# A change to a kernel

A Trainium2 kernel in raw Bass. Each change is traced through the code before it is run; then its result is given, and at the end why.

## The inputs

The reference program's inputs, by name, type and shape:

~~~text
x: float32 [32, 64, 128]
ctx_1024: float32 [32, 64, 128]
mask_Bx1x1xS2_bk0: bool [32, 1, 1, 64]
L0_xattn_Wq: float32 [128, 128]
L0_xattn_Wk: float32 [128, 128]
L0_xattn_Wv: float32 [128, 128]
L0_xattn_Wo: float32 [128, 128]
L0_ffn_router_w: float32 [16, 128]
L0_ffn_router_bias: float32 [16]
L0_ffn_up_proj: float32 [16, 128, 64]
L0_ffn_gate_proj: float32 [16, 128, 64]
L0_ffn_down_proj: float32 [16, 64, 128]
L0_ffn_sh_gate: float32 [128, 128]
L0_ffn_sh_up: float32 [128, 128]
L0_ffn_sh_down: float32 [128, 128]
~~~

## The kernel

This version passes the check below. Parts that the changes do not touch are left out, as marked.

~~~python
from contextlib import ExitStack
import numpy as np
import concourse.bass as bass
from concourse import mybir
F32 = mybir.dt.float32
F32R = mybir.dt.float32r
BF16 = mybir.dt.bfloat16
U8 = mybir.dt.uint8
U32 = mybir.dt.uint32
ALU = mybir.AluOpType
ACT = mybir.ActivationFunctionType
AX_X = mybir.AxisListType.X
P = 128
BATCHES, S, D = 32, 64, 128
HEADS, DK = 16, 8
TOKENS = BATCHES * S
TILES = TOKENS // P
BPT = P // S
HG = HEADS // 2
ROWS = HG * DK
PAIRS = HEADS // 2
DV = DK + 1
PW = 32
EXPERTS, E_DIM = 16, 64
EPAIRS = EXPERTS // 2
UNITS = EPAIRS + 1
GT = 4
GROUPS = TILES // GT
GN = GT * P
PARTS = 3
LN_EPS = 1e-5
W_MOE = 3 * UNITS * P
W_UNIT = 3 * P
W_STEP = W_MOE // TILES
SCORE_SCALE = float(DK) ** 0.5
def build_program(nc, x, ctx_nat, ctx_t, mask_row, mask_col, w_att, router_bias, w_moe, consts, ident_bf,
                  expert_sel, out):
    stack = ExitStack()
    with stack:
        def sb(name, shape, dt=F32):
            return stack.enter_context(nc.sbuf_tensor(name, shape, dt))
        def sem(name):
            return stack.enter_context(nc.semaphore(name))
        consts_sb = sb("consts_sb", [P, P + HG + 2 + EXPERTS])
        ident_sb = consts_sb[:, 0:P]
# ... lines 46 to 48 left out
        identb_sb = sb("identb_sb", [P, P], BF16)
        bias_sb = sb("bias_sb", [P, EXPERTS])
        sel_sb = sb("sel_sb", [PARTS * EXPERTS, EPAIRS, P], BF16)
        w_att_sb = sb("w_att_sb", [P, 4 * D + EXPERTS])
        wq_sb, wk_sb, wv_sb, wo_sb = (w_att_sb[:, i * D:(i + 1) * D] for i in range(4))
        wr_sb = w_att_sb[:, 4 * D:]
        w_moe_sb = sb("w_moe_sb", [P, W_MOE])
        w_hi = sb("w_hi", [P, W_MOE], F32R)
        w_lo = sb("w_lo", [P, W_MOE], F32R)
# ... lines 58 to 62 left out
        xt2_hi = sb("xt2_hi", [P, TOKENS], F32R)
        xt2_lo = sb("xt2_lo", [P, TOKENS], F32R)
        comb_t = sb("comb_t", [PARTS * EXPERTS, TOKENS], BF16)
# ... lines 66 to 91 left out
        pvt_sb = sb("pvt_sb", [P, 2 * P])
# ... lines 93 to 96 left out
        att = [sb(f"att{p}", [P, HEADS, DK]) for p in range(2)]
        att_t = [sb(f"att_t{p}", [P, P]) for p in range(2)]
# ... lines 99 to 104 left out
        xn2 = [sb(f"xn2_{p}", [P, D]) for p in range(2)]
        xt2 = [sb(f"xt2_{p}", [P, P]) for p in range(2)]
# ... lines 107 to 115 left out
        comb3 = sb("comb3", [P, TILES // 2, PARTS, EXPERTS], BF16)
# ... lines 117 to 122 left out
        banks = [stack.enter_context(nc.psum_tensor(f"bank{i}", [P, GN], F32)) for i in range(8)]
# ... lines 124 to 156 left out
        s_q_sb = sem("s_q_sb")
        s_k = sem("s_k")
        s_k_sb = sem("s_k_sb")
# ... lines 160 to 168 left out
        s_pvt_sb = sem("s_pvt_sb")
        s_pv = sem("s_pv")
        s_vwide = sem("s_vwide")
        s_iden = sem("s_iden")
        s_att = sem("s_att")
        s_at = sem("s_at")
        s_at_sb = sem("s_at_sb")
        s_wo = sem("s_wo")
        s_x1 = sem("s_x1")
# ... lines 178 to 183 left out
        s_xn2 = sem("s_xn2")
        s_xt2 = sem("s_xt2")
        s_xt2_hi = sem("s_xt2_hi")
        s_xt2_lo = sem("s_xt2_lo")
        s_w_hi = sem("s_w_hi")
        s_w_lo = sem("s_w_lo")
        s_logit = sem("s_logit")
        s_logit_sb = sem("s_logit_sb")
# ... lines 192 to 198 left out
        s_ct = sem("s_ct")
        s_ct_sb = sem("s_ct_sb")
        s_gate = sem("s_gate")
        s_up = sem("s_up")
        s_cb = sem("s_cb")
        s_sig = sem("s_sig")
        s_hid_u = sem("s_hid_u")
# ... lines 206 to 216 left out
        xt_ps, cmix_ps, v_ps, q_ps, k_ps = banks[0:5]
        count_ps = banks[7]
        score_ps = banks[5:7]
        pt_ps = [banks[7], banks[0]]
        pvt_ps = banks[1][:, 0:2 * P]
        pv_ps = banks[1][:, 2 * P:]
        at_ps = banks[2]
        wo_ps = banks[3]
        tail_ps = banks[4]
        gate_ps = banks[5:7]
        up_ps = [banks[7], banks[0]]
        cb_ps = banks[1:3]
        moe_ps = banks[3]
        yt_ps = banks[4]
        def bank_bf16(bank):
            return bank[:, :].bitcast(BF16)
        def paired_loop(eng, first, last, step):
            assert (last - first) % 2 == 0
            with eng.Fori(0, (last - first) // 2) as i:
                for parity in range(2):
                    step(i * 2 + (first + parity), (first + parity) % 2)
        LEAD, TRAIL = -1, 3
        def peel(step, t):
            step(t, t % 2, lambda lag: 0 <= t - lag < TILES)
        def pipeline(eng, step, slot=None):
            start, end = TRAIL + 1, TILES - 2
            for t in range(LEAD + 1, start):
                peel(step, t)
            with eng.Fori(0, (end - start) // 2) as i:
                for parity in range(2):
                    step(i * 2 + (start + parity), (start + parity) % 2, lambda lag: True)
            for t in range(end, TILES + TRAIL):
                peel(step, t)
                if slot is not None and t >= TILES - 1:
                    slot(0, t - (TILES - 1))
        IN_TAIL = TRAIL + 1
        def expert_slots(eng, slot):
            for m in range(IN_TAIL, UNITS):
                slot(0, m)
            with eng.Fori(0, GROUPS - 1) as i:
                for m in range(UNITS):
                    slot(i + 1, m)
            for m in range(2):
                slot(GROUPS, m)
        def exists(g, m, back=0):
            n = g * UNITS + m - back if isinstance(g, int) else 0
            return 0 <= n < GROUPS * UNITS
        def back_to_buffer(m):
            return {0: 1, 1: 3}.get(m, 2)
        def wait_hid(eng, g, m):
            if m == 0:
                eng.wait_ge(s_hid_u, g * UNITS + 1)
            elif m > 0:
                eng.wait_ge(s_hid, g * EPAIRS + m)
            else:
                eng.wait_ge(s_hid, g * EPAIRS + (m + 1))
        def expert_weights(eng, ops, half, written):
            tiles = slice(half * TILES // 2, (half + 1) * TILES // 2)
            shape = [P, TILES // 2, EXPERTS]
            eng.wait_ge(s_w_top, half + 1)
            for k, dst in ((0, comb), (1, comb_b)):
                last = ops.tensor_tensor(dst[:, tiles, :], dst[:, tiles, :], w_top[:, tiles, k:k + 1].broadcast_to(shape),
                                         ALU.mult)
            last.then_inc(written, 1)
            eng.wait_ge(written, 1)
            ops.tensor_tensor(comb[:, tiles, :], comb[:, tiles, :], comb_b[:, tiles, :], ALU.add).then_inc(written, 1)
            eng.wait_ge(written, 2)
            if half == 1:
                eng.wait_ge(s_ct, 2)
            for part in range(PARTS - 1):
                ops.tensor_copy(comb3[:, :, part, :], comb[:, tiles, :]).then_inc(written, 1)
                eng.wait_ge(written, 3 + 2 * part)
                ops.tensor_tensor(comb[:, tiles, :], comb[:, tiles, :], comb3[:, :, part, :],
                                  ALU.subtract).then_inc(written, 1)
                eng.wait_ge(written, 4 + 2 * part)
            ops.tensor_copy(comb3[:, :, PARTS - 1, :], comb[:, tiles, :]).then_inc(s_comb3, 1)
        def w_slice(w, u, kind):
            c = (3 * u + kind) * P
            return w[:, c:c + P]
        block = stack.enter_context(nc.Block())
        @block.sync
        def _(sp):
            sp.dma_start(x_sb[:, 0:GT, :], x_view[:, 0:GT, :]).then_inc(s_x[0], 16)
            sp.dma_start(consts_sb[:, :], consts).then_inc(s_const, 16)
            for p in range(2):
                sp.dma_start(ctx_sb[p][:, :, :], ctx_view[:, p * GT:(p + 1) * GT, :]).then_inc(s_ctx[p], 16)
                sp.dma_start(ctxt_sb[p][:, :], ctx_t[:, p * GN:(p + 1) * GN]).then_inc(s_ctxt[p], 16)
                sp.dma_start(x_sb[:, (p + 1) * GT:(p + 2) * GT, :], x_view[:, (p + 1) * GT:(p + 2) * GT, :]).then_inc(s_x[p + 1], 16)
            sp.dma_start(x_sb[:, 3 * GT:, :], x_view[:, 3 * GT:, :]).then_inc(s_x[3], 16)
            for p in range(2):
                g = p + 2
                sp.wait_ge(s_ctxv, g - 1)
                sp.dma_start(ctx_sb[p][:, :, :], ctx_view[:, g * GT:(g + 1) * GT, :]).then_inc(s_ctx[p], 16)
                sp.wait_ge(s_v, g - 1)
                sp.dma_start(ctxt_sb[p][:, :], ctx_t[:, g * GN:(g + 1) * GN]).then_inc(s_ctxt[p], 16)
            sp.dma_start(w_moe_sb[:, :], w_moe).then_inc(s_wmoe, 16)
            sp.dma_start(sel_sb[:, :, :], expert_sel).then_inc(s_wmoe, 16)
            sp.dma_start(identb_sb[:, :], ident_bf).then_inc(s_wmoe, 16)
            def store(g, p):
                sp.wait_ge(s_y, g + 1)
                sp.dma_start(out_view[:, bass.ds(g * GT, GT), :], x_sb[:, bass.ds(g * GT, GT), :]).then_inc(s_out[p], 16)
            paired_loop(sp, 0, GROUPS, store)
            for p in range(2):
                sp.wait_ge(s_out[p], 16 * GROUPS // 2)
        @block.gpsimd
        def _(pool):
# ... lines 323 to 330 left out
            def rstd1_of(g):
                p = g % 2
                pool.wait_ge(s_mv1, g + 1)
                nc.gpsimd.tensor_tensor(veps1[p][:, :], mv1[p][:, :, 1], eps_sb[:, :], ALU.add).then_inc(s_veps1, 1)
                pool.wait_ge(s_veps1, g + 1)
                nc.gpsimd.tensor_tensor(rstd1[p][:, :], veps1[p][:, :], neg_half[:, :], ALU.pow).then_inc(s_rstd1, 1)
            def mix_of(g):
                mix = mix_all[:, g * GT:(g + 1) * GT, :]
                blk = mix.rearrange("p t (b s) -> p (t b) s", b=BPT)
                pool.wait_ge(s_mrow, g + 1)
                nc.gpsimd.tensor_tensor(
                    blk, blk,
                    inv_half[:, g * GT * BPT:(g + 1) * GT * BPT].rearrange("p (b o) -> p b o", o=1)
                    .broadcast_to([P, GT * BPT, S]), ALU.mult).then_inc(s_mean, 1)
                pool.wait_ge(s_mean, g + 1)
                nc.gpsimd.tensor_tensor(mix, mix, ident_sb.rearrange("p (o s) -> p o s", o=1).broadcast_to([P, GT, P]),
                                        ALU.add).then_inc(s_mix, 1)
            def q_block(t, p, first):
                if not first:
                    pool.wait_ge(s_score[1], t - 1)
                nc.gpsimd.tensor_tensor(
                    q_blk[p][:, :, :, :],
                    q_all[:, bass.ds(t, 1), :, :].rearrange("p o g (c s) -> p (o g) c s", c=1).broadcast_to([P, 2, BPT, S]),
                    half_mask_sb.rearrange("p (o b e) -> p o b e", o=1, e=1).broadcast_to([P, 2, BPT, S]), ALU.mult)
            def k_blocks(t, p):
                for g in range(2):
                    last = nc.gpsimd.tensor_tensor(
                        k_blk[p][:, g, :, :],
                        k_all[:, bass.ds(t, 1), g, :].broadcast_to([P, HG, S]),
                        hmask_sb.rearrange("p (h o) -> p h o", o=1).broadcast_to([P, HG, S]), ALU.mult)
                last.then_inc(s_blk, 1)
# ... lines 362 to 374 left out
            k_blocks(1, 1)
            pool.wait_ge(s_q_sb, GROUPS)
            pool.wait_ge(s_k_sb, GROUPS)
            LOW_WEIGHTS = ((0, 1, 2), (3, 4), (5, 6), (7, 8))
            def low_weights(u):
                cols = slice(u * W_UNIT, (u + 1) * W_UNIT)
                pool.wait_ge(s_w_hi, min(TILES, -(-(u + 1) * W_UNIT // W_STEP)))
                nc.gpsimd.tensor_tensor(w_lo[:, cols], w_moe_sb[:, cols], w_hi[:, cols].bitcast(F32),
                                        ALU.subtract).then_inc(s_w_lo, 1)
            def step(t, p, on):
                if on(-2):
                    q_block(t + 2, p, first=False)
                if on(2):
                    pool.wait_ge(s_mv2, t - 1)
                    nc.gpsimd.tensor_tensor(veps2[p][:, :], mv2[p][:, 1:2], eps_sb[:, 0:1], ALU.add).then_inc(s_veps2, 1)
                    pool.wait_ge(s_veps2, t - 1)
                    nc.gpsimd.tensor_tensor(rstd2[p][:, :], veps2[p][:, :], neg_half[:, 0:1],
                                            ALU.pow).then_inc(s_rstd2, 1)
                    pool.wait_ge(s_rstd2, t - 1)
                    pool.wait_ge(s_nmean2, t - 1)
                    nc.gpsimd.tensor_tensor(bias2[p][:, :], neg_mean2[p][:, :], rstd2[p][:, :], ALU.mult).then_inc(s_bias2, 1)
                if on(-2):
                    k_blocks(t + 2, p)
                elif t - (TILES - 2) < len(LOW_WEIGHTS):
                    for u in LOW_WEIGHTS[t - (TILES - 2)]:
                        low_weights(u)
                if on(2):
                    cols = bass.ds((t - 2) * P, P)
                    pool.wait_ge(s_xt2_hi, t - 1)
                    nc.gpsimd.tensor_tensor(xt2_lo[:, cols], xt2[p][:, :], xt2_hi[:, cols].bitcast(F32),
                                            ALU.subtract).then_inc(s_xt2_lo, 1)
            pipeline(pool, step)
            expert_weights(pool, nc.gpsimd, 1, s_route[1])
        @block.scalar
        def _(act):
            act.dma_start(mcol8[:, :], mask_col).then_inc(s_mask_col, 16)
            act.dma_start(mrow8[:, :], mask_row.broadcast_to([P, TOKENS])).then_inc(s_mask_row, 16)
            act.dma_start(w_att_sb[:, :], w_att).then_inc(s_wproj, 16)
            act.dma_start(bias_sb[:, :], router_bias.broadcast_to([P, EXPERTS])).then_inc(s_wproj, 16)
            def mask_row_of(g):
                nc.scalar.copy(mix_all[:, g * GT:(g + 1) * GT, :].rearrange("p t k -> p (t k)"),
                               mrow8[:, g * GN:(g + 1) * GN]).then_inc(s_mrow, 1)
            act.wait_ge(s_mask_row, 16)
            mask_row_of(0)
            act.wait_ge(s_vcol, 1)
            def mask_ctx(g):
                act.wait_ge(s_ctx[g % 2], 16 * (g // 2 + 1))
                if g >= 2:
                    act.wait_ge(s_cmix, g - 1)
                for i in range(GT):
                    last = nc.scalar.mul(ctxv_sb[g % 2][:, i, :], ctx_sb[g % 2][:, i, :],
                                         valid_col[:, g * GT + i:g * GT + i + 1])
                last.then_inc(s_ctxv, 1)
            def project(g, p):
                act.wait_ge(s_xt, g + 1)
                nc.scalar.copy(xt_sb[p][:, :], xt_ps[:, :]).then_inc(s_xt_sb, 1)
                act.wait_ge(s_cmix, g + 1)
                nc.scalar.copy(cmix_sb[p][:, :], cmix_ps[:, :]).then_inc(s_cmix_sb, 1)
                if g + 1 < GROUPS:
                    mask_ctx(g + 1)
# ... lines 435 to 437 left out
                nc.scalar.copy(q_all[:, g * GT:(g + 1) * GT, :, :].rearrange("p t g s -> p g t s"),
                               q_ps[:, :].rearrange("p (g t s) -> p g t s", g=2, t=GT)).then_inc(s_q_sb, 1)
                act.wait_ge(s_k, g + 1)
                nc.scalar.copy(k_all[:, g * GT:(g + 1) * GT, :, :].rearrange("p t g s -> p g t s"),
                               k_ps[:, :].rearrange("p (g t s) -> p g t s", g=2, t=GT)).then_inc(s_k_sb, 1)
            mask_ctx(0)
            for g in range(1, GROUPS):
                mask_row_of(g)
            def step(t, p, on):
                q = 1 - p
                if isinstance(t, int) and t == TILES - 2:
                    tanh_of(0)
                if on(-1):
                    if isinstance(t, int) and t < 0:
                        act.wait_ge(s_vwide, 2)
                        act.wait_ge(s_vden, 2)
                        act.wait_ge(s_v_sb, 1)
                    elif isinstance(t, int) and t == 0:
                        act.wait_ge(s_v_sb, GROUPS)
                    nc.scalar.copy(v_blk[q][:, :, :, 0:2 * DV].rearrange("p b j w -> p (b j) w"),
                                   v_all[:, bass.ds(t + 1, 1), :, :, :, :].rearrange("p o b j e d -> p (o b j) (e d)"))\
                        .then_inc(s_vblk, 1)
                if on(0):
                    cols = bass.ds(t * W_STEP, W_STEP)
                    nc.scalar.copy(w_hi[:, cols], w_moe_sb[:, cols]).then_inc(s_w_hi, 1)
                def transposed(h):
                    act.wait_ge(s_pt[h], t + 1)
                    nc.scalar.copy(prob_t[p][:, h * GT:(h + 1) * GT, :],
                                   pt_ps[h][:, :].rearrange("p (j q) -> p j q", q=P)).then_inc(s_pt_sb[h], 1)
                def exponentials(g):
                    act.wait_ge(s_sub[g], t + 2)
                    nc.scalar.activation(prob[q][:, g * GN:(g + 1) * GN], prob[q][:, g * GN:(g + 1) * GN], ACT.Exp,
                                         scale=SCORE_SCALE).then_inc(s_exp[g], 1)
                if on(0):
                    transposed(0)
                if on(2):
                    act.wait_ge(s_bias2, t - 1)
                    nc.scalar.activation(xn2[p][:, :], x_sb[:, bass.ds(t - 2, 1), :].rearrange("p o d -> p (o d)"),
                                         ACT.Identity, scale=rstd2[p][:, :], bias=bias2[p][:, :]).then_inc(s_xn2, 1)
                if on(1):
                    act.wait_ge(s_at, t)
                    nc.scalar.copy(att_t[q][:, :], at_ps[:, 0:P]).then_inc(s_at_sb, 1)
                if on(0):
                    transposed(1)
                if on(2):
                    act.wait_ge(s_xt2, t - 1)
                    cols = bass.ds((t - 2) * P, P)
                    nc.scalar.copy(xt2[p][:, :], tail_ps[:, 0:P])
                    nc.scalar.copy(xt2_hi[:, cols], tail_ps[:, 0:P]).then_inc(s_xt2_hi, 1)
                if on(-1):
                    exponentials(0)
                if on(0):
                    act.wait_ge(s_pvt, t + 1)
                    nc.scalar.copy(pvt_sb[:, :], pvt_ps).then_inc(s_pvt_sb, 1)
                if on(-1):
                    exponentials(1)
            def tanh_of(half):
                tiles = slice(half * TILES // 2, (half + 1) * TILES // 2)
                act.wait_ge(s_top_f, (half + 1) * TILES // 2)
                nc.scalar.activation(half_tanh[:, tiles], gap[:, tiles], ACT.Tanh, scale=0.5).then_inc(s_tanh, 1)
            for g in range(GROUPS):
                project(g, g % 2)
            def slot(g, m):
                n, r = g * UNITS + m, m % 2
                if m == 2 and exists(g, m, back=UNITS):
                    act.wait_ge(s_down, g * UNITS)
                    nc.scalar.copy(moe_t[:, :], moe_ps[:, :]).then_inc(s_moe_sb, 1)
                if exists(g, m):
                    act.wait_ge(s_gate, n + 1)
                    if exists(g, m, back=2):
                        act.wait_ge(s_hid_u, n - back_to_buffer(m) + 1)
                    nc.scalar.activation(sig[r][:, :], gate_ps[r][:, :], ACT.Silu).then_inc(s_sig, 1)
                if isinstance(g, int) and (g, m) == (0, 1):
                    for k in range(2):
                        act.wait_ge(s_ct, k + 1)
                        nc.scalar.copy(comb_t[:, k * GN:(k + 1) * GN],
                                       bank_bf16(cb_ps[1 - k])[0:PARTS * EXPERTS, 0:GN]).then_inc(s_ct_sb, 1)
                if exists(g, m, back=1):
                    k = (m - 1) % 3
                    wait_hid(act, g, m - 1)
                    if exists(g, m, back=4):
                        act.wait_ge(s_down, n - 3)
                    nc.scalar.copy(hid_hi[k][:, :], hid[k][:, :]).then_inc(s_hid_hi, 1)
                if isinstance(g, int) and (g, m) == (0, UNITS - 1):
                    act.wait_ge(s_ct, 4)
                    nc.scalar.copy(comb_t[:, 2 * GN:4 * GN], bank_bf16(yt_ps)[0:PARTS * EXPERTS, 0:2 * GN])\
                        .then_inc(s_ct_sb, 1)
            act.wait_ge(s_wmoe, 48)
            pipeline(act, step, slot)
            tanh_of(1)
            expert_slots(act, slot)
            act.wait_ge(s_down, GROUPS * UNITS)
            nc.scalar.copy(moe_t[:, :], moe_ps[:, :]).then_inc(s_moe_sb, 1)
        @block.vector
        def _(dve):
            def norm1(g, p):
                dve.wait_ge(s_x[g], 16)
                for i in range(GT):
                    nc.vector.bn_stats(stats1[p][:, i, :], x_sb[:, g * GT + i, :]).then_inc(s_stat1, 1)
                dve.wait_ge(s_stat1, (g + 1) * GT)
                for i in range(GT):
                    last = nc.vector.bn_aggr(mv1[p][:, i, :], stats1[p][:, i, :])
                last.then_inc(s_mv1, 1)
            def scale1(g, p):
                dve.wait_ge(s_mv1, g + 1)
                dve.wait_ge(s_rstd1, g + 1)
                if g >= 2:
                    dve.wait_ge(s_xt, g - 1)
                for i in range(GT):
                    last = nc.vector.tensor_scalar(xn[p][:, i, :], x_sb[:, g * GT + i, :], mv1[p][:, i, 0:1],
                                                   rstd1[p][:, i:i + 1], ALU.subtract, ALU.mult)
                last.then_inc(s_xn, 1)
# ... lines 550 to 555 left out
            dve.wait_ge(s_nvalid, 1)
            nc.vector.tensor_scalar(n_valid[:, :], count_ps[:, 0:BATCHES], 1.0, None, ALU.max).then_inc(s_cnt, 1)
            nc.vector.tensor_scalar(none_valid[:, :], count_ps[:, 0:BATCHES], 0.0, None, ALU.is_equal).then_inc(s_cnt, 1)
            dve.wait_ge(s_cnt, 2)
            nc.vector.reciprocal(inv_valid[:, :], n_valid[:, :]).then_inc(s_cnt, 1)
# ... lines 561 to 575 left out
            def top_two(half):
                tiles = slice(half * TILES // 2, (half + 1) * TILES // 2)
                shape = [P, TILES // 2, EXPERTS]
                iota_bc = iota_sb.rearrange("p (o e) -> p o e", o=1).broadcast_to(shape)
                dve.wait_ge(s_top_f, (half + 1) * TILES // 2)
                for k, dst in ((0, comb), (1, comb_b)):
                    nc.vector.tensor_tensor(dst[:, tiles, :], iota_bc, top_f[:, tiles, k:k + 1].broadcast_to(shape),
                                            ALU.is_equal)
                dve.wait_ge(s_tanh, half + 1)
                for k, sign in ((0, -0.5), (1, 0.5)):
                    last = nc.vector.tensor_scalar(w_top[:, tiles, k], half_tanh[:, tiles], sign, 0.5, ALU.mult, ALU.add)
                last.then_inc(s_w_top, 1)
# ... lines 588 to 622 left out
                def row_max(g):
                    dve.wait_ge(s_score[g], t + 2)
                    nc.vector.tensor_reduce(smax[q][:, g * HG:(g + 1) * HG],
                                            score_ps[g][:, :].rearrange("p (h s) -> p h s", s=S), AX_X,
                                            ALU.max).then_inc(s_max[g], 1)
# ... lines 628 to 671 left out
            def result(g):
                rows = x_sb[:, bass.ds(g * GT, GT), :]
                dve.wait_ge(s_yt, g + 1)
                nc.vector.tensor_tensor(rows, yt_ps[:, :].rearrange("p (t d) -> p t d", d=D), rows,
                                        ALU.add).then_inc(s_y, 1)
            def slot(g, m):
                n, r, k = g * UNITS + m, m % 2, m % 3
                if exists(g, m):
                    dve.wait_ge(s_sig, n + 1)
                    dve.wait_ge(s_up, n + 1)
                    dst = hid_u[r] if m > 0 else hid[k]
                    nc.vector.tensor_tensor(dst[:, :], sig[r][:, :], up_ps[r][:, :], ALU.mult).then_inc(s_hid_u, 1)
                if exists(g, m, back=1):
                    kb = (m - 1) % 3
                    dve.wait_ge(s_hid_hi, n)
                    if exists(g, m, back=4):
                        dve.wait_ge(s_down, n - 3)
                    nc.vector.tensor_tensor(hid_lo[kb][:, :], hid[kb][:, :], hid_hi[kb][:, :].bitcast(F32),
                                            ALU.subtract).then_inc(s_hid_lo, 1)
                if exists(g, m) and m > 0:
                    dve.wait_ge(s_hid_u, n + 1)
                    dve.wait_ge(s_cb, g * EPAIRS + m)
                    nc.vector.tensor_tensor(hid[k][:, :], hid_u[r][:, :], cb_ps[r][:, :], ALU.mult).then_inc(s_hid, 1)
                if m == 3 and exists(g, m, back=UNITS):
                    result(g - 1)
            pipeline(dve, step, slot)
            top_two(1)
            expert_slots(dve, slot)
            result(GROUPS - 1)
        @block.tensor
        def _(pe):
            def keep_busy(products):
                for _ in range(products):
                    nc.tensor.matmul(score_ps[0][:, 0:P], half_sb[:, :], half_sb[:, :], start=True, stop=True)
# ... lines 706 to 708 left out
            nc.tensor.matmul(count_ps[:, 0:BATCHES], half_sb[:, :], valid_key[:, :], start=True,
                             stop=True).then_inc(s_nvalid, 1)
            keep_busy(6)
            pe.wait_ge(s_const, 16)
            def project(g, p, first=False):
                pe.wait_ge(s_xn, g + 1)
                if not first:
# ... lines 716 to 743 left out
                            last = nc.tensor.matmul(
                                dst[b * ROWS:(b + 1) * ROWS, hg * GT * S:(hg + 1) * GT * S],
                                w[:, hg * ROWS:(hg + 1) * ROWS],
                                src[p][:, :].rearrange("p (t b s) -> p t b s", b=BPT, s=S)[:, :, b, :],
                                start=True, stop=True)
                    last.then_inc(made, 1)
            def step(t, p, on):
                q = 1 - p
                once = isinstance(t, int)
                def transposes(h):
                    pe.wait_ge(s_exp[h], t + 1)
                    for j in range(GT):
                        c = (h * GT + j) * P
                        last = nc.tensor.transpose(pt_ps[h][:, j * P:(j + 1) * P], prob[p][:, c:c + P], ident_sb)
                    last.then_inc(s_pt[h], 1)
                def values(h):
                    pe.wait_ge(s_pt_sb[h], t + 1)
                    for c in range(GT):
                        j = h * GT + c
                        for b in range(BPT):
                            last = nc.tensor.matmul(
                                pvt_ps[c * PW:(c + 1) * PW, h * P + b * S:h * P + (b + 1) * S], v_blk[p][:, b, j, :],
                                prob_t[p][:, j, b * S:(b + 1) * S], start=True, stop=True, tile_position=(0, c * PW))
                    return last
                def scores(g):
                    if not (once and t < 0):
                        pe.wait_ge(s_sub[g], t + 1)
                    nc.tensor.matmul(score_ps[g][:, :], q_blk[q][:, g, :, :].rearrange("p b s -> p (b s)"),
                                     k_blk[q][:, g, :, :].rearrange("p h s -> p (h s)"), start=True,
                                     stop=True).then_inc(s_score[g], 1)
                if on(-1):
                    pe.wait_ge(s_blk, t + 2)
                    scores(0)
                if on(1):
                    pe.wait_ge(s_pvt_sb, t)
                    if once and t == 1:
                        pe.wait_ge(s_v_sb, GROUPS)
                    for g in range(2):
                        last = nc.tensor.transpose(pv_ps[:, g * P:(g + 1) * P], pvt_sb[:, g * P:(g + 1) * P], ident_sb)
                    last.then_inc(s_pv, 1)
                if on(0):
                    transposes(0)
                if on(-1):
                    scores(1)
                if on(1):
                    pe.wait_ge(s_att, t)
                    nc.tensor.transpose(at_ps[:, 0:P], att[q][:, :, :].rearrange("p h d -> p (h d)"),
                                        ident_sb).then_inc(s_at, 1)
                if on(0):
                    transposes(1)
                if on(2):
                    pe.wait_ge(s_xn2, t - 1)
                    if not (once and t < 3):
                        pe.wait_ge(s_logit_sb, t - 2)
                    if once and t == 2:
                        pe.wait_ge(s_k_sb, GROUPS)
                    nc.tensor.transpose(tail_ps[:, 0:P], xn2[p][:, :], ident_sb).then_inc(s_xt2, 1)
                if on(0):
                    pe.wait_ge(s_vblk, t + 1)
                    values(0)
                if on(1):
                    pe.wait_ge(s_at_sb, t)
                    if once and t == 1:
                        pe.wait_ge(s_q_sb, GROUPS)
                    nc.tensor.matmul(wo_ps[:, 0:D], att_t[q][:, :], wo_sb, start=True, stop=True).then_inc(s_wo, 1)
                if on(0):
                    values(1).then_inc(s_pvt, 1)
                if on(2):
                    pe.wait_ge(s_xt2_hi, t - 1)
                    nc.tensor.matmul(tail_ps[:, 0:EXPERTS], xt2[p][:, :], wr_sb, start=True,
                                     stop=True).then_inc(s_logit, 1)
            for g in range(GROUPS):
                if g == GROUPS - 1:
                    peel(step, LEAD)
                project(g, g % 2, first=g == 0)
            def three_products(out, w_parts, moving_parts, start, stop):
                (wh, wl), (mh, ml) = w_parts, moving_parts
                for k, (w, moving) in enumerate(((wh, mh), (wh, ml), (wl, mh))):
                    last = nc.tensor.matmul(out, w, moving, start=start and k == 0, stop=stop and k == 2)
                return last
            def sums_as_rows():
                for k in range(GT):
                    last = nc.tensor.transpose(yt_ps[:, k * P:(k + 1) * P], moe_t[:, k * P:(k + 1) * P], ident_sb)
                last.then_inc(s_yt, 1)
            def weights_as_rows(half, columns):
                pe.wait_ge(s_comb3, half + 1)
                for k in range(2):
                    for j in range(GT):
                        last = nc.tensor.transpose(columns(k)[:, j * P:(j + 1) * P],
                                                   comb3[:, k * GT + j, :, :].rearrange("p k e -> p (k e)"), identb_sb[:, :])
                    last.then_inc(s_ct, 1)
            def slot(g, m):
                n, r = g * UNITS + m, m % 2
                first_group = isinstance(g, int) and g == 0
                if exists(g, m):
                    cols = bass.ds(g * GN, GN)
                    x_parts = (xt2_hi[:, cols], xt2_lo[:, cols])
                    if m == 0:
                        pe.wait_ge(s_xt2_lo, g * GT + GT)
                    if first_group:
                        pe.wait_ge(s_w_lo, m + 1)
                    if exists(g, m, back=2):
                        pe.wait_ge(s_sig, n - back_to_buffer(m) + 1)
                    three_products(gate_ps[r][:, :], (w_slice(w_hi, m, 0), w_slice(w_lo, m, 0)), x_parts,
                                   True, True).then_inc(s_gate, 1)
                    if first_group and m == 1:
                        weights_as_rows(0, lambda k: bank_bf16(cb_ps[1 - k])[0:PARTS * EXPERTS, :])
                    if first_group and m == UNITS - 1:
                        weights_as_rows(1, lambda k: bank_bf16(yt_ps)[0:PARTS * EXPERTS, k * GN:(k + 1) * GN])
                    if first_group and m in (1, 2):
                        pe.wait_ge(s_ct_sb, m)
                    if exists(g, m, back=2):
                        pe.wait_ge(s_hid_u, n - back_to_buffer(m) + 1)
                    if m >= 3:
                        wait_hid(pe, g, m - 2)
                    elif m > 0 and not first_group:
                        wait_hid(pe, g, m - 3)
                    if m == 1 and not isinstance(g, int):
                        pe.wait_ge(s_ct_sb, 3)
                    three_products(up_ps[r][:, :], (w_slice(w_hi, m, 1), w_slice(w_lo, m, 1)), x_parts,
                                   True, True).then_inc(s_up, 1)
                    if m > 0:
                        nc.tensor.matmul(cb_ps[r][:, :], sel_sb[:, m - 1, :], comb_t[:, cols], start=True,
                                         stop=True).then_inc(s_cb, 1)
                if exists(g, m, back=2):
                    u = (m - 2) % UNITS
                    if u == 0 and exists(g, m, back=UNITS):
                        pe.wait_ge(s_moe_sb, g)
                    pe.wait_ge(s_hid_lo, n - 1)
                    three_products(moe_ps[:, :], (w_slice(w_hi, u, 2), w_slice(w_lo, u, 2)),
                                   (hid_hi[u % 3][:, :], hid_lo[u % 3][:, :]), u == 0, u == UNITS - 1).then_inc(s_down, 1)
                    if u == 0 and exists(g, m, back=UNITS):
                        sums_as_rows()
            pipeline(pe, step, slot)
            expert_slots(pe, slot)
            pe.wait_ge(s_moe_sb, GROUPS)
            sums_as_rows()
def host_layout(inputs):
    a = {k: np.asarray(v) for k, v in inputs.items()}
    c = np.ascontiguousarray
    mask = a["mask_Bx1x1xS2_bk0"].reshape(TOKENS)
    key_rows = mask.reshape(BATCHES, S).T
    ctx = a["ctx_1024"].reshape(TOKENS, D)
    def pairs(w):
        return w.transpose(1, 0, 2).reshape(D, EPAIRS, P)
    gate = np.concatenate([a["L0_ffn_sh_gate"].T[:, None, :], pairs(a["L0_ffn_gate_proj"])], axis=1)
    up = np.concatenate([a["L0_ffn_sh_up"].T[:, None, :], pairs(a["L0_ffn_up_proj"])], axis=1)
    down = np.concatenate([a["L0_ffn_sh_down"].T[:, None, :],
                           a["L0_ffn_down_proj"].reshape(EPAIRS, P, D).transpose(1, 0, 2)], axis=1)
    w_moe = np.stack([gate, up, down], axis=2).reshape(P, W_MOE)
    w_att = np.concatenate([a["L0_xattn_" + w].T for w in ("Wq", "Wk", "Wv", "Wo")] + [a["L0_ffn_router_w"].T], axis=1)
    ident = np.eye(P, dtype=np.float32)
    head_of_row = (np.arange(P) % ROWS) // DK
    head_mask = (head_of_row[:, None] == np.arange(HG)[None, :]).astype(np.float32)
    expert_of_row = np.arange(PARTS * EXPERTS) % EXPERTS
    expert_of_col = (2 * np.arange(EPAIRS)[:, None] + np.arange(P)[None, :] // E_DIM)
    sel = expert_of_row[:, None, None] == expert_of_col[None]
    bf16 = mybir.dt.np(BF16)
    half_mask = (np.arange(P)[:, None] // S == np.arange(2)[None, :]).astype(np.float32)
    iota = np.tile(np.arange(EXPERTS, dtype=np.float32), (P, 1))
    return {
        "x": c(a["x"].reshape(TOKENS, D)), "ctx_nat": c(ctx), "ctx_t": c(ctx.T),
        "mask_row": c(mask.reshape(1, TOKENS)),
        "mask_col": c(np.concatenate([mask.reshape(TILES, P).T, np.concatenate([key_rows, key_rows], axis=0)], axis=1)),
        "w_att": c(w_att), "router_bias": c(a["L0_ffn_router_bias"].reshape(1, EXPERTS)), "w_moe": c(w_moe),
        "consts": c(np.concatenate([ident, head_mask, half_mask, iota], axis=1)),
        "ident_bf": ident.astype(bf16), "expert_sel": sel.astype(bf16),
    }
def kernel(**inputs):
    import concourse.bacc as bacc
    from concourse.bass_utils import run_bass_kernel_spmd
    nc = bacc.Bacc("TRN2", target_bir_lowering=False, num_devices=1)
    arrays = host_layout(inputs)
    args = {n: nc.dram_tensor(n, a.shape, mybir.dt.from_np(a.dtype), kind="ExternalInput").ap()
            for n, a in arrays.items()}
    out = nc.dram_tensor("out", (TOKENS, D), F32, kind="ExternalOutput").ap()
    build_program(nc, out=out, **args)
    r = run_bass_kernel_spmd(nc, [arrays], core_ids=[0])
    return r.results[0]["out"].reshape(BATCHES, S, D)
~~~

## The check

Each version is built for the chip and then run in the instruction-level simulator with its race detector on. The run must end, and the outputs must be finite and agree with the reference within bounds. A version can fail by a data race, a semaphore race, a deadlock, NaN or inf, wrong values, a read of memory that it has not written, or a refusal by the build. The simulator fills memory that was never written with NaN and refuses most reads of bytes that still belong to an earlier tile.

## Change 1, to the kernel above

~~~diff
--- before.py
+++ after.py
@@ -220,14 +220,12 @@
         pt_ps = [banks[7], banks[0]]
         pvt_ps = banks[1][:, 0:2 * P]
         pv_ps = banks[1][:, 2 * P:]
-        at_ps = banks[2]
-        wo_ps = banks[3]
-        tail_ps = banks[4]
+        at_ps, wo_ps, tail_ps = (banks[2][:, k * P:(k + 1) * P] for k in range(3))
         gate_ps = banks[5:7]
         up_ps = [banks[7], banks[0]]
-        cb_ps = banks[1:3]
-        moe_ps = banks[3]
-        yt_ps = banks[4]
+        cb_ps = banks[3:5]
+        moe_ps = banks[1]
+        yt_ps = banks[2]
         def bank_bf16(bank):
             return bank[:, :].bitcast(BF16)
         def paired_loop(eng, first, last, step):
@@ -238,20 +236,17 @@
         LEAD, TRAIL = -1, 3
         def peel(step, t):
             step(t, t % 2, lambda lag: 0 <= t - lag < TILES)
-        def pipeline(eng, step, slot=None):
+        def pipeline(eng, step):
             start, end = TRAIL + 1, TILES - 2
             for t in range(LEAD + 1, start):
                 peel(step, t)
             with eng.Fori(0, (end - start) // 2) as i:
                 for parity in range(2):
                     step(i * 2 + (start + parity), (start + parity) % 2, lambda lag: True)
-            for t in range(end, TILES + TRAIL):
+            for t in range(end, TILES):
                 peel(step, t)
-                if slot is not None and t >= TILES - 1:
-                    slot(0, t - (TILES - 1))
-        IN_TAIL = TRAIL + 1
-        def expert_slots(eng, slot):
-            for m in range(IN_TAIL, UNITS):
+        def expert_slots(eng, slot, first):
+            for m in range(first, UNITS):
                 slot(0, m)
             with eng.Fori(0, GROUPS - 1) as i:
                 for m in range(UNITS):
@@ -404,6 +399,8 @@
                     nc.gpsimd.tensor_tensor(xt2_lo[:, cols], xt2[p][:, :], xt2_hi[:, cols].bitcast(F32),
                                             ALU.subtract).then_inc(s_xt2_lo, 1)
             pipeline(pool, step)
+            for t in range(TILES, TILES + TRAIL):
+                peel(step, t)
             expert_weights(pool, nc.gpsimd, 1, s_route[1])
         @block.scalar
         def _(act):
@@ -523,9 +520,16 @@
                     nc.scalar.copy(comb_t[:, 2 * GN:4 * GN], bank_bf16(yt_ps)[0:PARTS * EXPERTS, 0:2 * GN])\
                         .then_inc(s_ct_sb, 1)
             act.wait_ge(s_wmoe, 48)
-            pipeline(act, step, slot)
+            pipeline(act, step)
+            slot(0, 0)
+            peel(step, TILES)
+            slot(0, 1)
+            slot(0, 2)
+            peel(step, TILES + 1)
+            slot(0, 3)
+            slot(0, 4)
             tanh_of(1)
-            expert_slots(act, slot)
+            expert_slots(act, slot, 5)
             act.wait_ge(s_down, GROUPS * UNITS)
             nc.scalar.copy(moe_t[:, :], moe_ps[:, :]).then_inc(s_moe_sb, 1)
         @block.vector
@@ -694,9 +698,18 @@
                     nc.vector.tensor_tensor(hid[k][:, :], hid_u[r][:, :], cb_ps[r][:, :], ALU.mult).then_inc(s_hid, 1)
                 if m == 3 and exists(g, m, back=UNITS):
                     result(g - 1)
-            pipeline(dve, step, slot)
+            pipeline(dve, step)
+            peel(step, TILES)
+            slot(0, 0)
+            slot(0, 1)
+            slot(0, 2)
+            peel(step, TILES + 1)
+            slot(0, 3)
+            peel(step, TILES + 2)
+            slot(0, 4)
+            slot(0, 5)
             top_two(1)
-            expert_slots(dve, slot)
+            expert_slots(dve, slot, 6)
             result(GROUPS - 1)
         @block.tensor
         def _(pe):
@@ -747,6 +760,25 @@
                                 src[p][:, :].rearrange("p (t b s) -> p t b s", b=BPT, s=S)[:, :, b, :],
                                 start=True, stop=True)
                     last.then_inc(made, 1)
+            def values_as_rows(t):
+                pe.wait_ge(s_pvt_sb, t + 1)
+                for g in range(2):
+                    last = nc.tensor.transpose(pv_ps[:, g * P:(g + 1) * P], pvt_sb[:, g * P:(g + 1) * P], ident_sb)
+                last.then_inc(s_pv, 1)
+            def attention_transposed(t, p):
+                pe.wait_ge(s_att, t + 1)
+                nc.tensor.transpose(at_ps, att[p][:, :, :].rearrange("p h d -> p (h d)"), ident_sb).then_inc(s_at, 1)
+            def output_projection(t, p):
+                pe.wait_ge(s_at_sb, t + 1)
+                nc.tensor.matmul(wo_ps, att_t[p][:, :], wo_sb, start=True, stop=True).then_inc(s_wo, 1)
+            def norm_transposed(t, p):
+                pe.wait_ge(s_xn2, t + 1)
+                if not (isinstance(t, int) and t < 1):
+                    pe.wait_ge(s_logit_sb, t)
+                nc.tensor.transpose(tail_ps, xn2[p][:, :], ident_sb).then_inc(s_xt2, 1)
+            def router(t, p):
+                pe.wait_ge(s_xt2_hi, t + 1)
+                nc.tensor.matmul(tail_ps[:, 0:EXPERTS], xt2[p][:, :], wr_sb, start=True, stop=True).then_inc(s_logit, 1)
             def step(t, p, on):
                 q = 1 - p
                 once = isinstance(t, int)
@@ -775,43 +807,28 @@
                     pe.wait_ge(s_blk, t + 2)
                     scores(0)
                 if on(1):
-                    pe.wait_ge(s_pvt_sb, t)
                     if once and t == 1:
                         pe.wait_ge(s_v_sb, GROUPS)
-                    for g in range(2):
-                        last = nc.tensor.transpose(pv_ps[:, g * P:(g + 1) * P], pvt_sb[:, g * P:(g + 1) * P], ident_sb)
-                    last.then_inc(s_pv, 1)
+                    values_as_rows(t - 1)
                 if on(0):
                     transposes(0)
                 if on(-1):
                     scores(1)
                 if on(1):
-                    pe.wait_ge(s_att, t)
-                    nc.tensor.transpose(at_ps[:, 0:P], att[q][:, :, :].rearrange("p h d -> p (h d)"),
-                                        ident_sb).then_inc(s_at, 1)
+                    attention_transposed(t - 1, q)
                 if on(0):
                     transposes(1)
                 if on(2):
-                    pe.wait_ge(s_xn2, t - 1)
-                    if not (once and t < 3):
-                        pe.wait_ge(s_logit_sb, t - 2)
-                    if once and t == 2:
-                        pe.wait_ge(s_k_sb, GROUPS)
-                    nc.tensor.transpose(tail_ps[:, 0:P], xn2[p][:, :], ident_sb).then_inc(s_xt2, 1)
+                    norm_transposed(t - 2, p)
                 if on(0):
                     pe.wait_ge(s_vblk, t + 1)
                     values(0)
                 if on(1):
-                    pe.wait_ge(s_at_sb, t)
-                    if once and t == 1:
-                        pe.wait_ge(s_q_sb, GROUPS)
-                    nc.tensor.matmul(wo_ps[:, 0:D], att_t[q][:, :], wo_sb, start=True, stop=True).then_inc(s_wo, 1)
+                    output_projection(t - 1, q)
                 if on(0):
                     values(1).then_inc(s_pvt, 1)
                 if on(2):
-                    pe.wait_ge(s_xt2_hi, t - 1)
-                    nc.tensor.matmul(tail_ps[:, 0:EXPERTS], xt2[p][:, :], wr_sb, start=True,
-                                     stop=True).then_inc(s_logit, 1)
+                    router(t - 2, p)
             for g in range(GROUPS):
                 if g == GROUPS - 1:
                     peel(step, LEAD)
@@ -832,39 +849,41 @@
                         last = nc.tensor.transpose(columns(k)[:, j * P:(j + 1) * P],
                                                    comb3[:, k * GT + j, :, :].rearrange("p k e -> p (k e)"), identb_sb[:, :])
                     last.then_inc(s_ct, 1)
+            def gate(g, m):
+                n, r = g * UNITS + m, m % 2
+                if m == 0:
+                    pe.wait_ge(s_xt2_lo, g * GT + GT)
+                if isinstance(g, int):
+                    pe.wait_ge(s_w_lo, m + 1)
+                if exists(g, m, back=2):
+                    pe.wait_ge(s_sig, n - back_to_buffer(m) + 1)
+                three_products(gate_ps[r][:, :], (w_slice(w_hi, m, 0), w_slice(w_lo, m, 0)), x_parts(g),
+                               True, True).then_inc(s_gate, 1)
+            def up(g, m):
+                n, r = g * UNITS + m, m % 2
+                if exists(g, m, back=2):
+                    pe.wait_ge(s_hid_u, n - back_to_buffer(m) + 1)
+                if m >= 3:
+                    wait_hid(pe, g, m - 2)
+                elif m > 0 and not isinstance(g, int):
+                    wait_hid(pe, g, m - 3)
+                three_products(up_ps[r][:, :], (w_slice(w_hi, m, 1), w_slice(w_lo, m, 1)), x_parts(g),
+                               True, True).then_inc(s_up, 1)
+            def token_weights(g, m):
+                pe.wait_ge(s_ct_sb, min(m, 2) if isinstance(g, int) else 3)
+                nc.tensor.matmul(cb_ps[m % 2][:, :], sel_sb[:, m - 1, :], comb_t[:, bass.ds(g * GN, GN)], start=True,
+                                 stop=True).then_inc(s_cb, 1)
+            def x_parts(g):
+                return xt2_hi[:, bass.ds(g * GN, GN)], xt2_lo[:, bass.ds(g * GN, GN)]
             def slot(g, m):
-                n, r = g * UNITS + m, m % 2
-                first_group = isinstance(g, int) and g == 0
+                n = g * UNITS + m
                 if exists(g, m):
-                    cols = bass.ds(g * GN, GN)
-                    x_parts = (xt2_hi[:, cols], xt2_lo[:, cols])
-                    if m == 0:
-                        pe.wait_ge(s_xt2_lo, g * GT + GT)
-                    if first_group:
-                        pe.wait_ge(s_w_lo, m + 1)
-                    if exists(g, m, back=2):
-                        pe.wait_ge(s_sig, n - back_to_buffer(m) + 1)
-                    three_products(gate_ps[r][:, :], (w_slice(w_hi, m, 0), w_slice(w_lo, m, 0)), x_parts,
-                                   True, True).then_inc(s_gate, 1)
-                    if first_group and m == 1:
-                        weights_as_rows(0, lambda k: bank_bf16(cb_ps[1 - k])[0:PARTS * EXPERTS, :])
-                    if first_group and m == UNITS - 1:
+                    gate(g, m)
+                    if isinstance(g, int) and m == UNITS - 1:
                         weights_as_rows(1, lambda k: bank_bf16(yt_ps)[0:PARTS * EXPERTS, k * GN:(k + 1) * GN])
-                    if first_group and m in (1, 2):
-                        pe.wait_ge(s_ct_sb, m)
-                    if exists(g, m, back=2):
-                        pe.wait_ge(s_hid_u, n - back_to_buffer(m) + 1)
-                    if m >= 3:
-                        wait_hid(pe, g, m - 2)
-                    elif m > 0 and not first_group:
-                        wait_hid(pe, g, m - 3)
-                    if m == 1 and not isinstance(g, int):
-                        pe.wait_ge(s_ct_sb, 3)
-                    three_products(up_ps[r][:, :], (w_slice(w_hi, m, 1), w_slice(w_lo, m, 1)), x_parts,
-                                   True, True).then_inc(s_up, 1)
+                    up(g, m)
                     if m > 0:
-                        nc.tensor.matmul(cb_ps[r][:, :], sel_sb[:, m - 1, :], comb_t[:, cols], start=True,
-                                         stop=True).then_inc(s_cb, 1)
+                        token_weights(g, m)
                 if exists(g, m, back=2):
                     u = (m - 2) % UNITS
                     if u == 0 and exists(g, m, back=UNITS):
@@ -874,8 +893,23 @@
                                    (hid_hi[u % 3][:, :], hid_lo[u % 3][:, :]), u == 0, u == UNITS - 1).then_inc(s_down, 1)
                     if u == 0 and exists(g, m, back=UNITS):
                         sums_as_rows()
-            pipeline(pe, step, slot)
-            expert_slots(pe, slot)
+            pipeline(pe, step)
+            gate(0, 0)
+            values_as_rows(TILES - 1)
+            up(0, 0)
+            attention_transposed(TILES - 1, 1)
+            gate(0, 1)
+            weights_as_rows(0, lambda k: bank_bf16(cb_ps[1 - k])[0:PARTS * EXPERTS, :])
+            norm_transposed(TILES - 2, 0)
+            output_projection(TILES - 1, 1)
+            up(0, 1)
+            router(TILES - 2, 0)
+            token_weights(0, 1)
+            slot(0, 2)
+            norm_transposed(TILES - 1, 1)
+            slot(0, 3)
+            router(TILES - 1, 1)
+            expert_slots(pe, slot, 4)
             pe.wait_ge(s_moe_sb, GROUPS)
             sums_as_rows()
 def host_layout(inputs):
~~~

### Trace

1. Hunks, in order.
 - Bank map: `at_ps, wo_ps, tail_ps` become columns 0:128, 128:256 and 256:384 of bank 2. `cb_ps` moves to banks 3 and 4, `moe_ps` to bank 1, `yt_ps` to bank 2.
 - `pipeline` loses `slot` and stops at tile 15; `expert_slots` gains `first`.
 - Pool: peels 16, 17, 18 after the pipeline.
 - ACT and DVE: hand-interleaved peels and slots.
 - PE: helpers `values_as_rows` through `router`; `step` calls them. The waits on `s_k_sb` (t == 2) and `s_q_sb` (t == 1) go.
 - PE expert phase: `gate`, `up`, `token_weights`; `s_ct_sb` waits move to `token_weights`. The tail is written out by hand.

 Parts of `project`, of the DVE `step` and of `expert_weights` for half 0 are left out; nothing below rests on them unless stated.

2. Removed waits. The old `s_k_sb` and `s_q_sb` waits protected banks 4 and 3, formerly the tail and output-projection targets. Those targets are now in bank 2, which is `v_ps`. At t == 1 `pe.wait_ge(s_v_sb, GROUPS)` still stands before `values_as_rows(0)`, and the bank 2 writers follow it on PE. Banks 3 and 4 are next written by `weights_as_rows(0, ...)`. Long before, Pool ran `pool.wait_ge(s_q_sb, GROUPS)` and `pool.wait_ge(s_k_sb, GROUPS)`, and PE waits on the later `s_blk` increments. Closed.

3. Does the hand-written tail keep the data indices? `attention_transposed(15, 1)` waits `s_att` 16; `output_projection(15, 1)` waits `s_at_sb` 16. `norm_transposed(14, 0)` waits `s_xn2` 15 and `s_logit_sb` 14; `router(14, 0)` waits `s_xt2_hi` 15. Tile 15 uses 16, 15 and 16. The parities agree with ACT's `att_t[q]` at t = 16 and `xn2[p]` at t = 16 and 17. Closed.

4. Can the new tail deadlock?
 - PE: `gate(0,0)` needs `s_xt2_lo` 4 and `s_w_lo` 1. Pool produces weights 0, 1, 2 at t = 14, needing `s_w_hi` up to 6, since 3 * 384 / 216 rounds up to 6.
 - ACT does slot 0, then peel 16: xn2(14), the copy of `at_ps` for 15, xt2(14). PE supplies `s_at` 16 and `s_xt2` 15 without needing an expert slot of DVE.
 - ACT slot 1 needs `s_gate` 2, `s_ct` 1 and 2, and `s_hid_u` 1. DVE reaches slot 0 after peel 16, whose `s_wo` 16 PE issues before `token_weights(0, 1)`.
 - PE slot 2 needs `s_hid_lo` 1 from DVE slot 1, which needs `s_hid_hi` 1 from ACT slot 1. DVE slot 1's `s_cb` 1 precedes it on PE.
 - ACT slot 2 needs `s_hid` 1 from DVE slot 1; then peel 17 gives xn2(15). PE's slot 3 needs `s_hid_lo` 2 from DVE slot 2, ahead of DVE's peel 17.
 - `tanh_of(1)` needs `s_top_f` 16. DVE runs peel 18 before slots 4 and 5; slot 4 needs ACT slot 4, which precedes the tanh; slot 5 needs ACT slot 5, after it, and `top_two(1)` comes later still.

 No cycle appears in the printed lines.

5. Are the moved expert banks free?
 - `moe_ps`, bank 1: the last pvt read is closed by `s_pvt_sb` 16 and the pv use by `s_att` 16, both waited before slot 2.
 - `yt_ps`, bank 2: first written at m = 8 after `s_comb3` 2, which descends from the last logits through the top-two results.
 - `cb_ps`: `weights_as_rows` writes bank 4 then bank 3; `token_weights(0,1)` waits `s_ct_sb` 1 and writes bank 4, m = 2 waits 2 and writes bank 3. Later m = 1 waits 3, before the second half of `comb_t` is read.

 `up` of m >= 3 carries `wait_hid` ahead of the `cb_ps` rewrite on PE. Closed.

6. Legality: the outputs are [128,128] or [128,16] fp32 in 512-byte column ranges of one 2 KiB bank. Each matmul has `start=True, stop=True`, so the bits cleared over the bank end no open sum in the three ranges. The values survive the clear.

7. Is bank 2 used by one engine at a time in a middle trip, t = 8? The three ranges are disjoint in bytes, but the PSUM page of the Trainium skill states that two engines on the same bank and quadrant at once raise a collision, disjoint columns included, and that the hardware does not arbitrate.

 PE order on bank 2: `attention_transposed(7)`, then `norm_transposed(6, 0)`, `output_projection(7, 1)`, `router(6, 0)`. The second waits for `s_xn2` 7 and `s_logit_sb` 6.

 ACT order: `nc.scalar.activation(xn2[p]...)` increments `s_xn2` to 7, and only afterwards `act.wait_ge(s_at, t)` and `nc.scalar.copy(att_t[q][:, :], at_ps[:, 0:P])`. Hence `s_xn2` says nothing about the copy. `transposes(1)` between them waits `s_exp[1]`, incremented in the previous ACT step. The PE write to columns 256:384 is therefore unordered with the ACT read of columns 0:128, on all quadrants.

8. A second pair: after `s_xt2` 7, ACT copies `tail_ps[:, 0:P]` twice. PE meanwhile needs only `s_at_sb` 8, raised earlier on ACT, and the `values(0)` waits before it writes `wo_ps`. `values(0)` waits `s_pt_sb[0]`, also raised earlier on ACT. The write of columns 128:256 can overlap the ACT read of columns 256:384.

9. A third pair: after `s_wo`, the DVE consumer of `wo_ps` (its lines are left out) runs while PE goes on to `router(6, 0)`, whose wait is `s_xt2_hi`, an ACT count. In the version before, these targets lay in banks 2, 3 and 4, so none of these pairs shared a bank.

10. Could another wait order the pair of step 7 by accident? The `s_logit_sb` wait concerns the earlier tile's logits, before this `at_ps` copy. PE's first wait for that copy is `s_at_sb` in `output_projection`, after the `norm_transposed` write. The pair stays open from t = 2 on, through every loop trip.

11. Forecast: indices, buffer reuse and the slot order hold, with no deadlock found. The fault is the merged bank 2: PE writes one column range while ACT, and probably DVE, reads another with nothing ordering them. It recurs from t = 2 and precedes any tail effect. A detector that compares bytes only would let it pass, which leaves some chance; a bank-conflict report is the expected first failure.

Verdict before the run: it fails with a data race (chance of passing: 30 in 100).

### Result

The version failed with a data race.

~~~text
PsumBankConflict: PSUM bank conflict (core 0): PE WRITE(bank2) and the earlier Activation READ(bank2) both use PSUM bank 2, partitions 0-31, and nothing orders them: the earlier instruction is Activation instruction #63 and engine PE is only synchronized with Activation instructions through #62.
Prior Instruction I-472 : ACT TensorCopy wait:S[s_at]>=2 out=[dt.float32@att_t1_set:[[128, 128], [1, 128]]] in=[dt.float32@bank2_set:[[512, 128], [1, 128]]]  update:S[s_at_sb]++1
Current Instruction I-1730 :  PE Matmult wait:S[s_xn2]>=1 out=[dt.float32@bank2_set+256:[[512, 128], [1, 128]]] in=[dt.float32@consts_sb_set:[[154, 128], [1, 128]], dt.float32@xn2_0_set:[[128, 128], [1, 128]]] start_tensor_calc=True stop_tensor_calc=True is_transpose=True tile_size=(128, 128) tile_position=(0, 0)  update:S[s_xt2]++1
~~~

## Trying a fix

Step 7 found it: `I-1730`, PE, `s_xn2` at 1, against `I-472`, Activation #63, the `att_t1` copy. Steps 8 and 9 add pairs. `wo_ps` leaves bank 2; `s_at_sb` and `s_logit_sb` order the rest; bank 3's reuse follows DVE slot 0.

~~~diff
--- before.py
+++ after.py
@@ -221,5 +221,6 @@
         pvt_ps = banks[1][:, 0:2 * P]
         pv_ps = banks[1][:, 2 * P:]
-        at_ps, wo_ps, tail_ps = (banks[2][:, k * P:(k + 1) * P] for k in range(3))
+        at_ps, tail_ps = (banks[2][:, k * P:(k + 1) * P] for k in range(2))
+        wo_ps = banks[3][:, 0:P]
         gate_ps = banks[5:7]
         up_ps = [banks[7], banks[0]]
@@ -768,4 +769,6 @@
             def attention_transposed(t, p):
                 pe.wait_ge(s_att, t + 1)
+                if not (isinstance(t, int) and t < 2):
+                    pe.wait_ge(s_logit_sb, t - 1)
                 nc.tensor.transpose(at_ps, att[p][:, :, :].rearrange("p h d -> p (h d)"), ident_sb).then_inc(s_at, 1)
             def output_projection(t, p):
@@ -810,4 +813,5 @@
                     if once and t == 1:
                         pe.wait_ge(s_v_sb, GROUPS)
+                        pe.wait_ge(s_q_sb, GROUPS)
                     values_as_rows(t - 1)
                 if on(0):
@@ -820,4 +824,5 @@
                     transposes(1)
                 if on(2):
+                    pe.wait_ge(s_at_sb, t)
                     norm_transposed(t - 2, p)
                 if on(0):
@@ -900,9 +905,11 @@
             attention_transposed(TILES - 1, 1)
             gate(0, 1)
-            weights_as_rows(0, lambda k: bank_bf16(cb_ps[1 - k])[0:PARTS * EXPERTS, :])
+            pe.wait_ge(s_at_sb, TILES)
             norm_transposed(TILES - 2, 0)
             output_projection(TILES - 1, 1)
             up(0, 1)
             router(TILES - 2, 0)
+            pe.wait_ge(s_hid_u, 1)
+            weights_as_rows(0, lambda k: bank_bf16(cb_ps[1 - k])[0:PARTS * EXPERTS, :])
             token_weights(0, 1)
             slot(0, 2)
~~~

While the pipeline runs, bank 2 then holds only the attention and tail targets, and each PE write follows the reads before it. ACT raises `s_at_sb` without needing the norm transpose, so no cycle arises there. Bank 3 is rewritten after `s_hid_u` 1, which DVE raises after peel 16; that this peel holds the last read of `wo_ps` is likely but rests on left-out lines. The main risks are that order and a tail fault hidden so far. Chance of passing: 77 in 100.

The patched version gave wrong values.

~~~text
output 0 (32, 64, 128): relative error 2.580e-01 (under 2e-2 is asked for); farthest at (31, 3, 105): 18.567245483398438 for -2.8595244884490967
~~~

### A second try, on top of the first

The run shows the bank conflict gone and the first patch short: it trusted step 4's claim that DVE waits for `s_wo` 16 in peel 16. The message gives a relative error of 2.580e-01, farthest at batch 31, in tile 15; one wrong tile of 16 gives about 0.25. Likely, as the DVE lines are left out, `wo_ps` of tile 15 is read in peel 17, after slots 1 and 2. By then PE has rewritten bank 3, both with `weights_as_rows` and with `token_weights(0, 2)`. Semaphores order that read after the writes, so no race is reported. A repair can keep the bank until `s_xn2` 16, which follows the residual. Slot 2 needs both `cb_ps` banks earlier, but its down product can wait: `moe_ps` takes bank 3, and `cb_ps` banks 1 and 4, since bank 1 is free after `s_att` 16.

~~~diff
--- before.py
+++ after.py
@@ -225,6 +225,6 @@
         gate_ps = banks[5:7]
         up_ps = [banks[7], banks[0]]
-        cb_ps = banks[3:5]
-        moe_ps = banks[1]
+        cb_ps = [banks[1], banks[4]]
+        moe_ps = banks[3]
         yt_ps = banks[2]
         def bank_bf16(bank):
@@ -894,4 +894,6 @@
                     if u == 0 and exists(g, m, back=UNITS):
                         pe.wait_ge(s_moe_sb, g)
+                    if isinstance(g, int) and (g, m) == (0, 2):
+                        pe.wait_ge(s_xn2, TILES)
                     pe.wait_ge(s_hid_lo, n - 1)
                     three_products(moe_ps[:, :], (w_slice(w_hi, u, 2), w_slice(w_lo, u, 2)),
~~~

Bank 3 is untouched between `output_projection(15, 1)` and the first down product, which now follows `s_xn2` 16. To raise `s_xn2` 16 in ACT peel 17, ACT and DVE need of slot 2 only its gate, up and token weights, all issued before the new wait, so no cycle appears. Bank 1 is rewritten after `s_pvt_sb` 16 and `s_att` 16. The remaining risk is that the wrong tile came from another left-out consumer. Chance of passing: 86 in 100.

The patched version passed the check.

The run confirms that the bank conflict is gone, and it fits the reading that bank 3 had to outlast DVE's read of `wo_ps`; it was not run on a chip. That read is in left-out lines, and that peel 17 holds it is an inference. The patch cures the fault but gives back part of the bank map and holds the first down product for `s_xn2` 16. The first try's `pe.wait_ge(s_hid_u, 1)` and later `weights_as_rows(0, ...)` now look surplus; no run tested the hunks singly.

## Why change 1 failed

The PSUM page of the Trainium skill decides: TensorE writing while ScalarE reads the same bank and quadrant collides, disjoint columns included. Before the change `at_ps` was `banks[2]` and `tail_ps` was `banks[4]`, so the same order was safe. For a chip the page gives an error status and mostly wrong data in the colliding reads when the two overlap.

The first try brought a second fault. Its rule: a target's bank may be reused only after its last reader, and semaphores that place the reader after the overwrite leave no race to report, only wrong values. `wo_ps` shared bank 3 with `cb_ps[0]`, while the last residual was likely still unread. The patched version pairs `wo_ps` with `moe_ps`, whose first write can wait for the last `s_xn2`, a count that depends on that residual.

The trace in hindsight. Step 7 decided the first failure, and step 10 gave the first trip, t = 2. The result settles step 11's doubt: for two different engines in PSUM the checker works by bank and quadrant, not by bytes. Step 8's pair follows from printed lines but no message named it; step 9's rested on left-out DVE lines. The patched version orders `at_ps` against `tail_ps` and gives `wo_ps` its own bank while the pipeline runs. Step 4 placed DVE's wait for `s_wo` 16 in peel 16; the wrong values after the first try and the pass after the second speak for peel 17. That claim rested on left-out lines of the DVE `step` without saying so, although step 1 had said that nothing would. Its finding of no deadlock could not be seen in the first run, which the conflict stopped; the patched version, with added waits, ran to its end.

To carry over. When PSUM targets that had separate banks are packed into one, check every pair of accesses that two different engines make to that bank and quadrant, whatever their columns, and ask whether the later access waits, directly or through a chain of waits, for an increment on the earlier access itself or on a later compute instruction or drain of its engine, rather than for one that comes before it. When a target is moved out again, find its last reader before its new bank is reused: an ordered overwrite raises no race.
